# A change to a kernel

A Trainium2 kernel in raw Bass. Each change is traced through the code before it is run; then its result is given, and at the end why.

## The inputs

From the reference program:

~~~python
kernel_name = 'mk_adj_preln_d4_adj_r2_2c6823'
~~~

The reference program's inputs, by name, type and shape:

~~~text
x: float32 [4096, 256]
adj: float32 [4096, 4096]
L0_gnn_weightr: float32 [256, 256]
L0_gnn_weightd: float32 [256, 256]
L0_gnn_bias: float32 [256]
L1_gnn_W: float32 [256, 256]
L1_gnn_b: float32 [256]
L2_gnn_W: float32 [256, 256]
L2_gnn_b: float32 [256]
L3_gnn_W: float32 [256, 256]
L3_gnn_b: float32 [256]
~~~

## The kernel

This version passes the check below.

~~~python
import concourse.bass as bass
from concourse import mybir
from contextlib import ExitStack
P = 128
N = 4096
C = 256
T = N // P
KT = C // P
CHUNK = 512
CT = CHUNK // P
NCH = N // CHUNK
STREAMED = 3
STAGES = 3
BURST = 7
LENGTHS = (8, 10, 12, 14, 14, 14, 20, 21, 28, 28)
H_BOUND = C ** 0.5
G_SCALE = 2.0 ** 15 / H_BOUND
H_SCALE = 2.0 ** 10
LN_EPS = 1e-5
LEAK = 0.01
F32 = mybir.dt.float32
F16 = mybir.dt.float16
F8 = mybir.dt.float8e4
I32 = mybir.dt.int32
ALU = mybir.AluOpType
ACT = mybir.ActivationFunctionType
AX = mybir.AxisListType
def plan_partials():
    halves = [(ch, 0) for ch in range(STREAMED, NCH)] + [(ch, 1) for ch in reversed(range(STREAMED, NCH))]
    units = [(ch, c, n) for (ch, c), n in zip(halves[-len(LENGTHS):], LENGTHS)]
    bursts, u, at = [], 0, 0
    for j in range(T):
        there = 2 * (j // 2) + 2
        steps = []
        while len(steps) < BURST and u < len(units) and at < min(units[u][2], there):
            steps.append((u, at))
            at += 1
        if u < len(units) and at == units[u][2]:
            u, at = u + 1, 0
        bursts.append(steps)
    assert u == len(units)
    return units, bursts
def build(nc, x_in, adj, wr, wd, b0, w1t, b1, w2t, b2, w3, b3, out):
    ctx = ExitStack()
    with ctx:
        def sb(name, shape, dt):
            return ctx.enter_context(nc.sbuf_tensor(name, shape, dt))
        def sem(name):
            return ctx.enter_context(nc.semaphore(name))
        x_dram = nc.dram_tensor("x_between_layers", (N, C), F32, kind="Internal").ap()
        g_dram = nc.dram_tensor("g_next", (NCH, P, CT * 2 * C), F16, kind="Internal").ap()
        units, bursts = plan_partials()
        first_left = {(ch, c): n for ch, c, n in units}
        partial_dram = nc.dram_tensor("partial_sums", (len(units), P, CHUNK), F32, kind="Internal").ap()
        a8 = sb("a8", [P, T, N], F8)
        g = sb("g", [P, T, 2, C], F16)
        arena = sb("arena", [P, 4 * (N // 2)], F32)
        stage = arena[:, 0:STAGES * (N // 2)].rearrange("p (s n) -> p s n", s=STAGES)
        def part(first, words):
            return arena[:, first:first + words]
        CW = CT * C
        pooledT = part(0, 2 * CW).rearrange("p (b k n) -> p b k n", b=2, k=KT)
        pooled_parts = part(0, 2 * CW).bitcast(F16).rearrange("p (b s k n) -> p b s k n", b=2, s=2, k=KT)
        x = part(2 * CW, 2 * CW).rearrange("p (b t c) -> p b t c", b=2, t=CT)
        update = part(4 * CW, CW).rearrange("p (t c) -> p t c", t=CT)
        gfull = part(5 * CW, CW).rearrange("p (t c) -> p t c", t=CT)
        g_out = part(6 * CW, CW).bitcast(F16).rearrange("p (t s c) -> p t s c", t=CT, s=2)
        w_raw = part(4 * CW, 3 * KT * C).rearrange("p (l k n) -> p l k n", l=3, k=KT)
        partial_out = part(6 * CW, CW).rearrange("p (b n) -> p b n", b=2)
        partial_in = part(7 * CW, CW).rearrange("p (k n) -> p k n", k=KT)
        w_in_raw = part(7 * CW, 2 * KT * C).rearrange("p (w k n) -> p w k n", w=2, k=KT)
        diag = part(7 * CW, CW // 2).bitcast(F16).rearrange("p (b t n) -> p b t n", b=2, t=CT)
        odd_diag = part(7 * CW + CW // 2, CT * P).rearrange("p (t n) -> p t n", t=CT)
        slots = sb("slots", [P, 6, KT, C], F32)
        y0 = slots[:, 0]
        x_pairs = slots[:, 1:3]
        w_in = slots[:, 3:5].rearrange("p w k n -> p (w k n)").bitcast(F16) \
            .rearrange("p (w s k n) -> p w s k n", w=2, s=2, k=KT)
        hT = slots[:, 5].rearrange("p a c -> p (a c)").bitcast(F16) \
            .rearrange("p (s k b n) -> p s k b n", s=2, k=KT, b=2)
        w_proj = slots[:, 0:4].rearrange("p l k n -> p (l k n)").bitcast(F16) \
            .rearrange("p (l s k n) -> p l s k n", l=4, s=2, k=KT)
        bias = slots[:, 4:6].rearrange("p s a c -> p (s a) c")
        ident = sb("ident", [P, P], F32)
        rowsum = sb("rowsum", [P, T, 2], F32)
        deg1 = sb("deg1", [P, T], F32)
        deg = sb("deg", [P, T], F32)
        deg_bits = sb("deg_bits", [P, T], I32)
        deg_odd = sb("deg_odd", [P, T], F32)
        deg_even = sb("deg_even", [P, T], F32)
        dinv1 = sb("dinv1", [P, T], F32)
        dinv = sb("dinv", [P, T], F32)
        out_scale = sb("out_scale", [P, 4, T], F32)
        g_scale = sb("g_scale", [P, 4, T], F32)
        wmax_part = sb("wmax_part", [P, 1], F32)
        wmax = sb("wmax", [P, 2], F32)
        maxes_part = sb("maxes_part", [P, 4], F32)
        maxes = sb("maxes", [P, 4], F32)
        w_unit = sb("w_unit", [P, 2, 3], F32)
        pooled_unit = sb("pooled_unit", [P, 2], F32)
        stats = sb("stats", [P, CT, 6], F32)
        mv = sb("mv", [P, CT, 2], F32)
        radicand = sb("radicand", [P, CT], F32)
        root = sb("root", [P, CT], F32)
        y0_scale = sb("y0_scale", [P, 2], F32)
        ln_scale = sb("ln_scale", [P, CT], F32)
        ln_bias = sb("ln_bias", [P, CT], F32)
        newton_a = sb("newton_a", [P, T], F32)
        newton_b = sb("newton_b", [P, T], F32)
        bank = [ctx.enter_context(nc.psum_tensor(f"bank{k}", [P, CHUNK], F32)) for k in range(8)]
        def acc(ch):
            k = 2 * ((ch + 1) % 2)
            return bank[k], bank[k + 1]
        def acc_streamed(ch):
            return bank[2 * ch], bank[2 * ch + 1]
        def y_of(ch, q):
            return bank[4 + 2 * ((ch + 1) % 2) + q // 2][:, (q % 2) * C:(q % 2 + 1) * C]
        partial_bank, input_bank = bank[6], bank[7]
        w_in_loaded = sem("w_in_loaded")
        bias_in = sem("bias_in")
        proj_in = sem("proj_in")
        x_pair_in = [sem("x_pair_in0"), sem("x_pair_in1")]
        stage_in = [sem(f"stage_in{s}") for s in range(STAGES)]
        partial_copied = sem("partial_copied")
        partial_stored = [sem("partial_stored0"), sem("partial_stored1")]
        partial_loaded = sem("partial_loaded")
        partial_added = sem("partial_added")
        partial_summed = sem("partial_summed")
        x_in_sb = [sem("x_in_sb0"), sem("x_in_sb1")]
        x_stored = [sem("x_stored0"), sem("x_stored1")]
        g_spilled = sem("g_spilled")
        g_in = [sem(f"g_in{k}") for k in range(NCH)]
        ident_made = sem("ident_made")
        wmax_part_made = sem("wmax_part_made")
        wmax_made = sem("wmax_made")
        diag_added = sem("diag_added")
        a8_made = sem("a8_made")
        streamed = sem("streamed")
        h_made = sem("h_made")
        hT_done = sem("hT_done")
        hT_copied = sem("hT_copied")
        hT_low = sem("hT_low")
        w_in_made = sem("w_in_made")
        y0_done = sem("y0_done")
        g0_made = sem("g0_made")
        maxes_part_made = sem("maxes_part_made")
        maxes_made = sem("maxes_made")
        pooled_unit_made = sem("pooled_unit_made")
        w_proj_made = sem("w_proj_made")
        acc_done = sem("acc_done")
        group_used = sem("group_used")
        diag_patched = sem("diag_patched")
        pooled_made = sem("pooled_made")
        pooled_hi = sem("pooled_hi")
        pooled_lo = sem("pooled_lo")
        last_y_done = sem("last_y_done")
        last_x_made = sem("last_x_made")
        y_done = sem("y_done")
        y_read = sem("y_read")
        tanh_in = sem("tanh_in")
        tanh_done = sem("tanh_done")
        gfull_made = sem("gfull_made")
        ln_made = sem("ln_made")
        hi_made = sem("hi_made")
        g_made = sem("g_made")
        x_made = sem("x_made")
        odd_made = sem("odd_made")
        odd_diag_made = sem("odd_diag_made")
        diag_made = sem("diag_made")
        waits_past = sem("waits_past")
        dve_step = sem("dve_step")
        pool_step = sem("pool_step")
        block = ctx.enter_context(nc.Block())
        x_in_pairs = x_in.rearrange("(i b p) c -> i p b c", p=P, b=2)
        def chunks_of(a):
            return a.rearrange("(n t p) c -> n p t c", p=P, t=CT)
        def partials_up_to(ch):
            return sum(1 for uch, _, _ in units if uch <= ch)
        copied_behind = {j: [] for j in range(T)}
        for j, steps in enumerate(bursts):
            for u, at in steps:
                if at == units[u][2] - 1:
                    copied_behind[min(j + 3, T - 1)].append(u)
        def buffer_of(ch):
            return ch % 2 if ch < NCH - 1 else 0
        def wait_past(eng, sem_, value):
            eng.wait_ge(sem_, value)
            if not isinstance(value, int):
                eng.sem_inc(waits_past, 1)
        @block.sync
        def _(sp):
            sp.dma_start(x_pairs[:, 0], x_in_pairs[0]).then_inc(x_pair_in[0], 16)
            def load_blocks(m, blocks, first):
                for k in range(2 * blocks):
                    if not (first and k < STAGES):
                        sp.wait_ge(a8_made, m * 6 + (k + 1 - STAGES))
                    sp.dma_start(stage[:, k % STAGES, :],
                                 adj[bass.ds((m * 3 + k // 2) * P, P), (k % 2) * (N // 2):(k % 2 + 1) * (N // 2)]) \
                        .then_inc(stage_in[k % STAGES], 16)
                    if first and k == 0:
                        for i, w in enumerate((wr, wd)):
                            sp.dma_start(w_in_raw[:, i], w.rearrange("(k p) n -> p k n", p=P)).then_inc(w_in_loaded, 16)
                    if first and k == 1:
                        sp.dma_start(x_pairs[:, 1], x_in_pairs[1]).then_inc(x_pair_in[1], 16)
            load_blocks(0, 3, True)
            with nc.sync.Fori(1, T // 3) as m:
                load_blocks(m, 3, False)
            load_blocks(T // 3, T % 3, False)
            sp.wait_ge(a8_made, 2 * T)
            for k, w in enumerate((w1t, w2t, w3)):
                sp.dma_start(w_raw[:, k], w.rearrange("(k p) n -> p k n", p=P)).then_inc(proj_in, 16)
            for b in range(2):
                sp.dma_start(x[:, b], chunks_of(x_in)[b]).then_inc(x_in_sb[b], 16)
            sp.wait_ge(y0_done, T // 2)
            for l, b in enumerate((b0, b1, b2, b3)):
                sp.dma_start(bias[:, l, :], b.rearrange("(a c) -> a c", a=1).to_broadcast([P, C])) \
                    .then_inc(bias_in, 16)
            def after_chunk(layer, ch, b, src, src_ch):
                n = ch + layer * NCH
                sp.wait_ge(x_made, n + 1)
                sp.dma_start(chunks_of(x_dram if layer < 3 else out)[ch], x[:, b]).then_inc(x_stored[b], 16)
                if layer < 3:
                    sp.wait_ge(g_made, n + 1)
                    g_flat = g_out.rearrange("p t s c -> p (t s c)")
                    if isinstance(ch, int) and ch == NCH - 1:
                        sp.wait_ge(acc_done, (layer + 1) * NCH - STREAMED)
                        sp.dma_start(g[:, ch * CT:].rearrange("p t s c -> p (t s c)"), g_flat).then_inc(g_in[ch], 16)
                    else:
                        sp.dma_start(g_dram[ch], g_flat).then_inc(g_spilled, 16)
                if src is not None:
                    sp.wait_ge(x_stored[b], (ch - b) * 8 + (16 + layer * (NCH // 2) * 16))
                    sp.dma_start(x[:, b], chunks_of(src)[src_ch]).then_inc(x_in_sb[b], 16)
            for ch in range(NCH):
                after_chunk(0, ch, ch % 2, x_in if ch < NCH - 2 else x_dram, (ch + 2) % NCH)
            for layer in range(1, 4):
                src = x_dram
                with nc.sync.Fori(0, NCH // 2 - 1) as pair:
                    for b in range(2):
                        after_chunk(layer, pair * 2 + b, b, src, pair * 2 + (b + 2))
                for b in range(2 if layer < 3 else 1):
                    after_chunk(layer, NCH - 2 + b, b, x_dram if layer < 3 else None, b)
            for q in range(CT):
                sp.wait_ge(last_x_made, q + 1)
                sp.dma_start(chunks_of(out)[NCH - 1, :, q, :], x[:, 1, q, :]).then_inc(x_stored[1], 16)
            sp.wait_ge(x_stored[0], 16 * 4 * (NCH // 2))
            sp.wait_ge(x_stored[1], 16 * (4 * (NCH // 2) + CT - 1))
        @block.gpsimd
        def _(pool):
            pool.memset(ident[:, :], 0.0).then_inc(pool_step, 1)
            pool.wait_ge(pool_step, 1)
            pool.affine_select(out=ident[:, :], in_=ident[:, :], compare_op=ALU.not_equal, fill=1.0,
                               base=0, pattern=[[-1, P]], channel_multiplier=1).then_inc(ident_made, 1)
            pool.wait_ge(wmax_part_made, 1)
            pool.partition_all_reduce(wmax[:, 0:1], wmax_part[:, 0:1], P,
                                      bass.bass_isa.ReduceOp.max).then_inc(wmax_made, 1)
            pool.wait_ge(ident_made, 1)
            for j in range(T):
                pool.wait_ge(a8_made, 2 * j + 2)
                at = a8[:, j, j * P:(j + 1) * P]
                pool.tensor_tensor(at, at, ident[:, :], ALU.add, saturate=False).then_inc(diag_added, 1)
                if j == T - 1:
                    pool.wait_ge(maxes_part_made, 2)
                    pool.partition_all_reduce(maxes[:, :], maxes_part[:, :], P, bass.bass_isa.ReduceOp.max) \
                        .then_inc(maxes_made, 1)
                for u in copied_behind[j]:
                    pool.wait_ge(partial_copied, u + 1)
                    pool.dma_start(partial_dram[u], partial_out[:, u % 2, :]).then_inc(partial_stored[u % 2], 16)
            def load_partials(ch):
                for u, (uch, c, _) in enumerate(units):
                    if uch == ch:
                        pool.wait_ge(partial_stored[u % 2], 16 * (u // 2 + 1))
                        pool.dma_start(partial_in[:, c, :], partial_dram[u]).then_inc(partial_loaded, 16)
            def add_partials(ch):
                pool.wait_ge(partial_loaded, 16 * partials_up_to(ch))
                pool.wait_ge(pooled_made, 2 * (ch + 1))
                for c in range(KT):
                    if (ch, c) in first_left:
                        at = pooledT[:, buffer_of(ch), c, :]
                        pool.tensor_tensor(at, at, partial_in[:, c, :], ALU.add).then_inc(partial_added, 1)
                if ch + 1 < NCH:
                    pool.wait_ge(partial_added, partials_up_to(ch))
                    load_partials(ch + 1)
            def patch_diagonal(layer, ch):
                if layer == 0 and ch < STREAMED:
                    pool.wait_ge(streamed, T)
                else:
                    pool.wait_ge(acc_done, layer * NCH + ch + 1 - STREAMED)
                if layer == 2:
                    pool.tensor_tensor(odd_diag[:, :, :], ident.rearrange("p (a n) -> p a n", a=1).to_broadcast([P, CT, P]),
                                       deg_odd[:, ch * CT:(ch + 1) * CT].rearrange("p (t a) -> p t a", a=1)
                                       .to_broadcast([P, CT, P]), ALU.mult).then_inc(odd_diag_made, 1)
                    pool.wait_ge(odd_diag_made, ch + 1)
                for q in range(CT):
                    at = a8[:, ch * CT + q, (ch * CT + q) * P:(ch * CT + q + 1) * P]
                    last = pool.tensor_tensor(at, at, odd_diag[:, q, :] if layer == 2 else ident[:, :],
                                              ALU.subtract if layer == 0 else ALU.add, saturate=False)
                    if layer == 2 and q == CT - 1:
                        last.then_inc(diag_patched, 1)
                        pool.wait_ge(diag_patched, 2 * NCH + ch + 1)
                        return
                last.then_inc(diag_patched, 1)
            def bring_back(layer, k):
                group = g[:, k * CT:(k + 1) * CT].rearrange("p t s c -> p (t s c)")
                pool.wait_ge(group_used, layer * (NCH - 1) + k + 1)
                pool.wait_ge(g_spilled, 16 * (layer * (NCH - 1) + k + 1))
                pool.dma_start(group, g_dram[k]).then_inc(g_in[k], 16)
            load_partials(STREAMED)
            pool.wait_ge(odd_made, 1)
            for layer in range(3):
                for ch in range(NCH - 1):
                    if layer == 0 and ch >= STREAMED:
                        add_partials(ch)
                    patch_diagonal(layer, ch)
                for k in range(NCH - 1):
                    if layer == 0 and k == NCH - 3:
                        add_partials(NCH - 1)
                    bring_back(layer, k)
                patch_diagonal(layer, NCH - 1)
        @block.tensor
        def _(pe):
            def transpose_h(i):
                pe.wait_ge(h_made, i + 1)
                for k in range(KT):
                    for b in range(2):
                        last = nc.tensor.transpose(input_bank[:, (k * 2 + b) * P:(k * 2 + b + 1) * P],
                                                   x_pairs[:, i % 2, b, k * P:(k + 1) * P], ident[:, :])
                last.then_inc(hT_done, 1)
            def input_product(i):
                pe.wait_ge(hT_low, i + 1)
                for b in range(2):
                    for k in range(KT):
                        for h, w in ((0, 0), (0, 1), (1, 0)):
                            last = nc.tensor.matmul(input_bank[:, b * C:(b + 1) * C], hT[:, h, k, b, :],
                                                    w_in[:, i // (T // 4), w, k, :],
                                                    start=(k == 0 and h + w == 0), stop=(k == KT - 1 and h == 1))
                last.then_inc(y0_done, 1)
            def pool_half(bank_, ch, c, j, first, last):
                for s in range(2):
                    done = nc.tensor.matmul(bank_[:, :], g[:, j, s, c * P:(c + 1) * P],
                                            a8[:, j, ch * CHUNK:(ch + 1) * CHUNK],
                                            start=(first and s == 0), stop=(last and s == 1))
                return done
            def pool_block(banks, ch, j, last_block=True):
                for c in range(KT):
                    done = pool_half(banks[c], ch, c, j, j == 0, last_block and j == T - 1)
                return done
            def partial_burst(steps):
                for u, j in steps:
                    ch, c, n = units[u]
                    if j == 0 and u > 0:
                        pe.wait_ge(partial_copied, u)
                    done = pool_half(partial_bank, ch, c, j, j == 0, j == n - 1)
                    if j == n - 1:
                        done.then_inc(partial_summed, 1)
            pe.wait_ge(ident_made, 1)
            transpose_h(0)
            pe.wait_ge(w_in_made, 1)
            input_product(0)
            for i in range(T // 2):
                pe.wait_ge(g0_made, i + 1)
                if i + 1 < T // 2:
                    transpose_h(i + 1)
                for b in range(2):
                    j = 2 * i + b
                    pe.wait_ge(diag_added, j + 1)
                    for ch in range(STREAMED):
                        last = pool_block(acc_streamed(ch), ch, j)
                    last.then_inc(streamed, 1)
                    partial_burst(bursts[j])
                    if b == 0 and i + 1 < T // 2:
                        input_product(i + 1)
            def early(ch):
                return min(first_left.get((ch, c), 0) for c in range(KT)) + 10
            def pool_chunk(layer, ch, n, before, diagonal):
                if layer is not None:
                    wait_past(pe, diag_patched, (layer - 1) * NCH + (ch + 1))
                last_of_layer = ch == NCH - 1
                done, groups = None, 0
                for j in range(T):
                    if layer is not None and j % CT == 0:
                        wait_past(pe, g_in[j // CT], layer * 16)
                    if layer is None:
                        for c in range(KT):
                            first = first_left.get((ch, c), 0)
                            if j >= first:
                                done = pool_half(acc(ch)[c], ch, c, j, j == first, j == T - 1)
                    else:
                        done = pool_block(acc(ch), ch, j, last_block=not diagonal)
                    passed = (j + 1) // CT
                    if last_of_layer and done is not None and groups < passed < NCH and not diagonal:
                        done.then_inc(group_used, passed - groups)
                        groups = passed
                    for at, step in before:
                        if j == at:
                            step()
                if diagonal:
                    for q in range(CT):
                        for c in range(KT):
                            for s in range(2):
                                done = nc.tensor.matmul(
                                    acc(ch)[c][:, q * P:(q + 1) * P],
                                    g[:, ch * CT + q, s, c * P:(c + 1) * P], diag[:, ch % 2, q, :],
                                    start=False, stop=(q == CT - 1 and s == 1))
                done.then_inc(acc_done, 1)
            def project_tile(y, q, k, parity, weights):
                for p, w in ((0, 0), (0, 1), (1, 0)):
                    done = nc.tensor.matmul(y, pooled_parts[:, parity, p, k, q * P:(q + 1) * P], weights[:, w, k, :],
                                            start=(k == 0 and p + w == 0), stop=(k == KT - 1 and p == 1))
                return done
            def project(ch, n, weights):
                pe.wait_ge(pooled_lo, n * 2 - (2 * NCH - 4))
                pe.wait_ge(y_read, n - 1)
                for q in range(CT):
                    for k in range(KT):
                        done = project_tile(y_of(ch, q), q, k, ch % 2, weights)
                done.then_inc(y_done, 1)
            def untranspose(ch):
                pe.wait_ge(pooled_made, ch * 2 + 2)
                if ch >= STREAMED:
                    pe.wait_ge(partial_added, partials_up_to(ch))
                if ch == 0:
                    pe.wait_ge(partial_copied, len(units))
                if ch == 1:
                    pe.wait_ge(pooled_made, 2 * STREAMED)
                if ch >= 2:
                    pe.wait_ge(y_read, ch - 1)
                for q in range(CT):
                    for k in range(KT):
                        done = nc.tensor.transpose(y_of(ch, q)[:, k * P:(k + 1) * P],
                                                   pooledT[:, buffer_of(ch), k, q * P:(q + 1) * P], ident[:, :])
                done.then_inc(y_done, 1)
            for ch in range(STREAMED, NCH):
                if ch == STREAMED:
                    pe.wait_ge(pooled_made, 2)
                    before = [(2, lambda: untranspose(0)), (8, lambda: untranspose(1)),
                              (16, lambda: untranspose(2))]
                    pool_chunk(None, ch, None, before, False)
                else:
                    pool_chunk(None, ch, ch, [(early(ch), lambda: untranspose(ch - 1))], False)
            def pool_layer(layer, diagonal):
                for ch in range(NCH):
                    n = layer * NCH + ch
                    w = w_proj[:, layer - 1] if ch == 0 else w_proj[:, layer]
                    before = [(3 if ch > 0 else 6, lambda: project(ch - 1, n - 1, w))]
                    if diagonal:
                        before.append((T - 1, lambda: pe.wait_ge(diag_made, ch + 1)))
                    pool_chunk(layer, ch, n, before, diagonal)
            pe.wait_ge(w_proj_made, 1)
            with nc.tensor.Fori(1, 3) as layer:
                pool_layer(layer, False)
            pool_layer(3, True)
            pe.wait_ge(y_read, 4 * NCH - 1)
            pe.wait_ge(pooled_lo, 2 * 3 * NCH + 1)
            for q in range(CT):
                project_tile(bank[4 + q][:, 0:C], q, 0, (NCH - 1) % 2, w_proj[:, 3])
            pe.wait_ge(pooled_lo, 2 * 3 * NCH + 2)
            for q in range(CT):
                done = project_tile(bank[4 + q][:, 0:C], q, 1, (NCH - 1) % 2, w_proj[:, 3])
                done.then_inc(last_y_done, 1)
        @block.scalar
        def _(act):
            def convert(j):
                for h in range(2):
                    k = 2 * j + h
                    act.wait_ge(stage_in[k % STAGES], 16 * (k // STAGES + 1))
                    nc.scalar.activation(a8[:, j, h * (N // 2):(h + 1) * (N // 2)], stage[:, k % STAGES, :],
                                         ACT.Copy, accum_out=rowsum[:, j, h:h + 1], saturate=False) \
                        .then_inc(a8_made, 1)
            def copy_hT(i):
                act.wait_ge(hT_done, i + 1)
                if i > 0:
                    act.wait_ge(y0_done, i)
                nc.scalar.activation(hT[:, 0].rearrange("p k b n -> p (k b n)"), input_bank[:, :], ACT.Relu) \
                    .then_inc(hT_copied, 1)
                if i + 2 < T // 2:
                    act.dma_start(x_pairs[:, i % 2], x_in_pairs[i + 2]).then_inc(x_pair_in[i % 2], 16)
            for j in range(T):
                convert(j)
                if j == 0:
                    copy_hT(0)
                for u in copied_behind[j]:
                    act.wait_ge(partial_summed, u + 1)
                    if u >= 2:
                        act.wait_ge(partial_stored[u % 2], 16 * (u // 2))
                    nc.scalar.copy(partial_out[:, u % 2, :], partial_bank[:, :]).then_inc(partial_copied, 1)
                if j % 2 == 0 and j > 0:
                    copy_hT(j // 2)
            act.wait_ge(streamed, T)
            for ch in range(STREAMED):
                if ch == 2:
                    act.wait_ge(y_done, 1)
                for c in range(KT):
                    nc.scalar.copy(pooledT[:, ch % 2, c, :], acc_streamed(ch)[c][:, :]).then_inc(pooled_made, 1)
            def copy_pooled(ch):
                act.wait_ge(acc_done, ch - (STREAMED - 1))
                act.wait_ge(y_done, ch if ch == NCH - 1 else ch - 1)
                for c in range(KT):
                    nc.scalar.copy(pooledT[:, buffer_of(ch), c, :], acc(ch)[c][:, :]).then_inc(pooled_made, 1)
            def pooled_high(parity, n, src=None):
                act.wait_ge(y_done, n - 1)
                for c in range(KT):
                    nc.scalar.activation(pooled_parts[:, parity, 0, c, :], src[c] if src else acc(parity)[c][:, :],
                                         ACT.Copy, scale=pooled_unit[:, 1:2]).then_inc(pooled_hi, 1)
            def g_hi(layer, n):
                if layer == 3:
                    return
                if layer == 2:
                    act.wait_ge(tanh_in, n - (2 * NCH - 1))
                    nc.scalar.activation(update[:, :, :], update[:, :, :], ACT.Tanh).then_inc(tanh_done, 1)
                if layer == 0 and n < NCH - 1:
                    act.wait_ge(ln_made, n + 1)
                    for q in range(CT):
                        last = nc.scalar.activation(gfull[:, q, :], x[:, n % 2, q, :], ACT.Relu,
                                                    bias=ln_bias[:, q:q + 1], scale=ln_scale[:, q:q + 1])
                    last.then_inc(gfull_made, 1)
                act.wait_ge(gfull_made, n + 1)
                if layer > 0 or not isinstance(n, int) or n > 0:
                    act.wait_ge(g_spilled, n * 16 - layer * 16)
                nc.scalar.activation(g_out[:, :, 0, :], gfull[:, :, :], ACT.Relu).then_inc(hi_made, 1)
            for b in range(2):
                act.wait_ge(partial_stored[b], 16 * ((len(units) + 1 - b) // 2))
            copied_after = {0: 3, 1: 4, 2: 5, 4: 6, 5: 7}
            for ch in range(NCH):
                if ch == NCH - 2:
                    act.wait_ge(pooled_unit_made, 1)
                    act.wait_ge(partial_added, len(units))
                    pooled_high((NCH - 1) % 2, NCH - 1, [pooledT[:, buffer_of(NCH - 1), c, :] for c in range(KT)])
                g_hi(0, ch)
                if ch in copied_after:
                    copy_pooled(copied_after[ch])
            for layer in range(1, 4):
                if layer < 3:
                    act.wait_ge(g_in[NCH - 1], 16 * layer)
                with nc.scalar.Fori(0, NCH // 2) as pair:
                    for b in range(2):
                        n = pair * 2 + (layer * NCH + b)
                        act.wait_ge(acc_done, n - (STREAMED - 1))
                        pooled_high(b, n)
                        g_hi(layer, n)
        @block.vector
        def _(dve):
            class Steps:
                def __init__(self):
                    self.base, self.taken = 0, 0
                def after(self, ins, before_norm=False):
                    ins.then_inc(dve_step, 1)
                    self.taken += 1
                    if before_norm:
                        wait_past(dve, dve_step, self.base + self.taken)
                    else:
                        dve.wait_ge(dve_step, self.base + self.taken)
                def loop(self, start, stop, body, per_pass):
                    total = self.base + self.taken
                    with nc.vector.Fori(start, stop) as i:
                        self.base = (i - start) * per_pass + total
                        self.taken = 0
                        body(i)
                        assert self.taken == per_pass, (self.taken, per_pass)
                    self.base = 0
                    self.taken = total + per_pass * (stop - start)
            st = Steps()
            after = st.after
            V = nc.vector
            def rsqrt(dst, src, a, b):
                after(V.tensor_scalar(a.bitcast(I32), src.bitcast(I32), 1, None, ALU.logical_shift_right))
                after(V.tensor_scalar(dst.bitcast(I32), a.bitcast(I32), -1.0, float(0x5f3759df),
                                      ALU.mult, ALU.add))
                for _ in range(3):
                    after(V.tensor_tensor(a, dst, dst, ALU.mult))
                    after(V.scalar_tensor_tensor(b, a, -0.5, src, ALU.mult, ALU.mult))
                    after(V.scalar_tensor_tensor(dst, b, 1.5, dst, ALU.add, ALU.mult))
            RSQRT_STEPS = 11
            def norm_stats(tiles, n, var_out, factor=1.0):
                for q in range(n):
                    last = V.bn_stats(stats[:, q, :], tiles[:, q, :])
                after(last, before_norm=True)
                for q in range(n):
                    last = V.bn_aggr(mv[:, q, :], stats[:, q, :])
                after(last)
                after(V.tensor_scalar(var_out, mv[:, 0:n, 1], LN_EPS, factor, ALU.add, ALU.mult))
            def pair_step(i, parity, norm, weigh):
                if norm:
                    tiles = x_pairs[:, parity]
                    wait_past(dve, x_pair_in[parity], (i - parity) * 8 + 16)
                    norm_stats(tiles, 2, radicand[:, 2:4], H_SCALE ** -2)
                if weigh:
                    dve.wait_ge(hT_copied, i)
                    V.scalar_tensor_tensor(hT[:, 1].rearrange("p k b n -> p (k b n)"), input_bank[:, :], 0.0,
                                           hT[:, 0].rearrange("p k b n -> p (k b n)"), ALU.max, ALU.subtract) \
                        .then_inc(hT_low, 1)
                if weigh:
                    cols = bass.ds((i - 1) * 2, 2)
                    dve.wait_ge(a8_made, i * 4)
                    after(V.scalar_tensor_tensor(radicand[:, 0:2], rowsum[:, cols, 0], 1.0, rowsum[:, cols, 1],
                                                 ALU.add, ALU.add))
                    V.tensor_copy(deg1[:, cols], radicand[:, 0:2])
                used = slice(0 if weigh else 2, 4 if norm else 2)
                rsqrt(root[:, used], radicand[:, used], newton_a[:, used], newton_b[:, used])
                if norm:
                    for b in range(2):
                        last = V.tensor_scalar(tiles[:, b, :], tiles[:, b, :], mv[:, b, 0:1],
                                               root[:, 2 + b:3 + b], ALU.subtract, ALU.mult)
                    last.then_inc(h_made, 1)
                if weigh:
                    V.tensor_copy(dinv1[:, cols], root[:, 0:2])
                    after(V.tensor_scalar(y0_scale[:, :], root[:, 0:2], 2.0 / C / H_SCALE, None, ALU.mult))
                    dve.wait_ge(y0_done, i)
                    for b in range(2):
                        last = V.tensor_scalar(y0[:, b, :], input_bank[:, b * C:(b + 1) * C],
                                               y0_scale[:, b:b + 1], None, ALU.mult)
                    after(last)
                    pair = g[:, cols]
                    after(V.tensor_copy(pair[:, :, 0, :], y0[:, :, :]))
                    V.tensor_tensor(pair[:, :, 1, :], y0[:, :, :], pair[:, :, 0, :], ALU.subtract) \
                        .then_inc(g0_made, 1)
                    dve.wait_ge(g0_made, i)
            pair_step(0, 0, True, False)
            dve.wait_ge(w_in_loaded, 16 * 2)
            V.tensor_reduce(wmax_part[:, 0:1], w_in_raw.rearrange("p w k n -> p (w k n)"), AX.X, ALU.max,
                            apply_absolute_value=True).then_inc(wmax_part_made, 1)
            dve.wait_ge(wmax_made, 1)
            after(V.tensor_scalar(wmax[:, 0:1], wmax[:, 0:1], C * 2.0 ** -15, 1e-30, ALU.mult, ALU.max))
            after(V.reciprocal(wmax[:, 1:2], wmax[:, 0:1]))
            after(V.tensor_scalar(wmax[:, 1:2], wmax[:, 1:2], C / 2, None, ALU.mult))
            after(V.tensor_scalar(w_in[:, :, 0], w_in_raw[:, :], wmax[:, 1:2], None, ALU.mult))
            V.scalar_tensor_tensor(w_in[:, :, 1], w_in_raw[:, :], wmax[:, 1:2], w_in[:, :, 0],
                                   ALU.mult, ALU.subtract).then_inc(w_in_made, 1)
            dve.wait_ge(h_made, 1)
            pair_step(1, 1, True, True)
            st.loop(1, T // 4, lambda m: [pair_step(m * 2 + b, b, True, True) for b in range(2)],
                    2 * (3 + 1 + RSQRT_STEPS + 3))
            pair_step(T // 2, 0, False, True)
            after(V.tensor_scalar(deg[:, :], deg1[:, :], -1.0, 1.0, ALU.add, ALU.max))
            V.tensor_reduce(maxes_part[:, 3:4], deg[:, :], AX.X, ALU.max).then_inc(maxes_part_made, 1)
            dve.wait_ge(proj_in, 16 * 3)
            V.tensor_reduce(maxes_part[:, 0:3], w_raw.rearrange("p l k n -> p l (k n)"), AX.X, ALU.max,
                            apply_absolute_value=True).then_inc(maxes_part_made, 1)
            V.tensor_scalar(out_scale[:, 0, :], dinv1[:, :], wmax[:, 0:1], None, ALU.mult)
            rsqrt(dinv[:, :], deg[:, :], newton_a[:, :], newton_b[:, :])
            V.tensor_scalar(out_scale[:, 1, :], dinv[:, :], 1.0 / G_SCALE, None, ALU.mult)
            V.tensor_scalar(out_scale[:, 2, :], dinv1[:, :], 1.0 / G_SCALE, None, ALU.mult)
            after(V.reciprocal(newton_a[:, :], deg[:, :]))
            V.tensor_scalar(out_scale[:, 3, :], newton_a[:, :], 1.0 / G_SCALE, None, ALU.mult)
            V.tensor_scalar(g_scale[:, 1, :], dinv[:, :], G_SCALE, None, ALU.mult)
            V.tensor_scalar(g_scale[:, 2, :], dinv1[:, :], G_SCALE, None, ALU.mult)
            V.memset(g_scale[:, 3, :], G_SCALE)
            after(V.tensor_copy(deg_bits[:, :], deg[:, :]))
            after(V.tensor_scalar(deg_bits[:, :], deg_bits[:, :], 1, None, ALU.bitwise_and))
            V.tensor_copy(deg_odd[:, :], deg_bits[:, :]).then_inc(odd_made, 1)
            dve.wait_ge(odd_made, 1)
            after(V.tensor_tensor(deg_even[:, :], deg[:, :], deg_odd[:, :], ALU.subtract))
            after(V.memset(w_proj[:, 0], 0.0))
            for k in range(KT):
                V.tensor_copy(w_proj[:, 0, 0, k, k * P:(k + 1) * P], ident[:, :])
            dve.wait_ge(maxes_made, 1)
            V.tensor_scalar(w_unit[:, 0, :], maxes[:, 0:3], 2.0 ** -14, 1e-30, ALU.mult, ALU.max)
            after(V.tensor_scalar(pooled_unit[:, 0:1], maxes[:, 3:4], 1.0, 2.0, ALU.add, ALU.mult))
            V.reciprocal(pooled_unit[:, 1:2], pooled_unit[:, 0:1]).then_inc(pooled_unit_made, 1)
            after(V.reciprocal(w_unit[:, 1, :], w_unit[:, 0, :]))
            for l in range(3):
                V.tensor_scalar(out_scale[:, l + 1, :], out_scale[:, l + 1, :], w_unit[:, 0, l:l + 1],
                                pooled_unit[:, 0:1], ALU.mult, ALU.mult)
                last = V.tensor_scalar(w_proj[:, l + 1, 0], w_raw[:, l], w_unit[:, 1, l:l + 1], None, ALU.mult)
            V.tensor_scalar(out_scale[:, 0, T - CT:], out_scale[:, 0, T - CT:], pooled_unit[:, 0:1], None, ALU.mult)
            after(last)
            for l in range(3):
                last = V.scalar_tensor_tensor(w_proj[:, l + 1, 1], w_raw[:, l], w_unit[:, 1, l:l + 1],
                                              w_proj[:, l + 1, 0], ALU.mult, ALU.subtract)
            last.then_inc(w_proj_made, 1)
            dve.wait_ge(w_proj_made, 1)
            dve.wait_ge(bias_in, 16 * 4)
            def make_diag(ch, parity):
                for q in range(CT):
                    last = V.tensor_scalar(diag[:, parity, q, :], ident[:, :],
                                           deg_even[:, bass.ds(ch * CT + q, 1)], None, ALU.mult)
                last.then_inc(diag_made, 1)
            def scale_y(layer, ch, parity):
                n = ch + layer * NCH
                dve.wait_ge(y_done, n + 1)
                for q in range(CT):
                    last = V.scalar_tensor_tensor(update[:, q, :], y_of(parity, q),
                                                  out_scale[:, layer, bass.ds(ch * CT + q, 1)],
                                                  bias[:, layer, :], ALU.mult, ALU.add)
                last.then_inc(y_read, 1)
                dve.wait_ge(y_read, n + 1)
                if layer == 0:
                    after(V.scalar_tensor_tensor(update[:, :, :], update[:, :, :], LEAK, update[:, :, :],
                                                 ALU.mult, ALU.max))
            def new_x(layer, ch, parity):
                n = ch + layer * NCH
                xs = x[:, parity]
                if layer == 2:
                    V.tensor_copy(stats[:, 0, 0:1], update[:, CT - 1, 0:1]).then_inc(tanh_in, 1)
                    dve.wait_ge(tanh_done, ch + 1)
                dve.wait_ge(x_in_sb[parity], (n - parity) * 8 + 16)
                if layer == 3:
                    V.scalar_tensor_tensor(xs, update[:, :, :], 0.0, xs, ALU.max, ALU.add).then_inc(x_made, 1)
                    dve.wait_ge(x_made, n + 1)
                    return
                V.tensor_tensor(xs, update[:, :, :], xs, ALU.add).then_inc(x_made, 1)
                wait_past(dve, x_made, n + 1)
                norm_stats(xs, CT, radicand[:, 0:CT])
                rsqrt(root[:, 0:CT], radicand[:, 0:CT], newton_a[:, 0:CT], newton_b[:, 0:CT])
                after(V.tensor_tensor(ln_scale[:, :], root[:, 0:CT], g_scale[:, layer + 1, bass.ds(ch * CT, CT)],
                                      ALU.mult))
                if layer == 0 and ch < NCH - 1:
                    V.scalar_tensor_tensor(ln_bias[:, :], mv[:, :, 0], -1.0, ln_scale[:, :],
                                           ALU.mult, ALU.mult).then_inc(ln_made, 1)
                    return
                for q in range(CT):
                    last = V.tensor_scalar(gfull[:, q, :], xs[:, q, :], mv[:, q, 0:1],
                                           ln_scale[:, q:q + 1], ALU.subtract, ALU.mult)
                last.then_inc(gfull_made, 1)
            def g_lo(layer, ch):
                n = ch + layer * NCH
                dve.wait_ge(gfull_made, n + 1)
                dve.wait_ge(hi_made, n + 1)
                V.scalar_tensor_tensor(g_out[:, :, 1, :], gfull[:, :, :], 0.0, g_out[:, :, 0, :],
                                       ALU.max, ALU.subtract).then_inc(g_made, 1)
                dve.wait_ge(g_made, n + 1)
            def pooled_low(ch, parity, n, src=None):
                for c in range(KT):
                    dve.wait_ge(pooled_hi, n * 2 - (2 * NCH - 3 - c))
                    V.scalar_tensor_tensor(pooled_parts[:, parity, 1, c, :], src[c] if src else acc(ch)[c][:, :],
                                           pooled_unit[:, 1:2], pooled_parts[:, parity, 0, c, :],
                                           ALU.mult, ALU.subtract).then_inc(pooled_lo, 1)
            def finish(layer, ch, parity):
                pooled_low(parity, parity, ch + layer * NCH)
                scale_y(layer, ch, parity)
                new_x(layer, ch, parity)
                if layer < 3:
                    g_lo(layer, ch)
            scale_y(0, 0, 0)
            for ch in range(NCH):
                new_x(0, ch, ch % 2)
                if ch + 2 < NCH:
                    scale_y(0, ch + 1, (ch + 1) % 2)
                if ch + 2 == NCH:
                    pooled_low(ch + 1, (ch + 1) % 2, ch + 1, [pooledT[:, buffer_of(ch + 1), c, :] for c in range(KT)])
                g_lo(0, ch)
                if ch + 2 == NCH:
                    scale_y(0, ch + 1, (ch + 1) % 2)
            norm_steps = 3 + RSQRT_STEPS + 1
            finish_steps = [None, norm_steps, norm_steps, 0]
            for layer in range(1, 4):
                def pair_of_chunks(pair):
                    for b in range(2):
                        ch = pair * 2 + b
                        if layer == 3:
                            dve.wait_ge(acc_done, ch + (3 * NCH + 1 - STREAMED))
                        finish(layer, ch, b)
                        if layer == 3:
                            make_diag_ahead(ch, b)
                def make_diag_ahead(ch, b):
                    make_diag(ch + 2, b)
                if layer < 3:
                    st.loop(0, NCH // 2, pair_of_chunks, 2 * finish_steps[layer])
                else:
                    for b in range(2):
                        make_diag(b, b)
                    st.loop(0, NCH // 2 - 1, pair_of_chunks, 0)
                    finish(3, NCH - 2, 0)
            pooled_low(NCH - 1, (NCH - 1) % 2, 4 * NCH - 1)
            dve.wait_ge(x_in_sb[1], 16 * 4 * (NCH // 2))
            for q in range(CT):
                dve.wait_ge(last_y_done, q + 1)
                after(V.scalar_tensor_tensor(update[:, q, :], bank[4 + q][:, 0:C],
                                             out_scale[:, 3, T - CT + q:T - CT + q + 1], bias[:, 3, :],
                                             ALU.mult, ALU.add))
                V.scalar_tensor_tensor(x[:, 1, q, :], update[:, q, :], 0.0, x[:, 1, q, :], ALU.max, ALU.add) \
                    .then_inc(last_x_made, 1)
_INS = ["x", "adj", "L0_gnn_weightr", "L0_gnn_weightd", "L0_gnn_bias", "L1_gnn_W", "L1_gnn_b",
        "L2_gnn_W", "L2_gnn_b", "L3_gnn_W", "L3_gnn_b"]
def kernel(**inputs):
    import numpy as _np
    import concourse.bacc as _bacc
    from concourse import mybir as _mybir
    from concourse.bass_utils import run_bass_kernel_spmd as _run
    nc = _bacc.Bacc("TRN2", target_bir_lowering=False, num_devices=1)
    arrays, args = {}, []
    for name in _INS:
        a = _np.asarray(inputs[name])
        if name in ("L1_gnn_W", "L2_gnn_W"):
            a = a.T
        a = _np.ascontiguousarray(a)
        arrays[f"in_{name}"] = a
        args.append(nc.dram_tensor(f"in_{name}", a.shape, _mybir.dt.from_np(a.dtype), kind="ExternalInput").ap())
    out = nc.dram_tensor("out", (4096, 256), _mybir.dt.float32, kind="ExternalOutput").ap()
    build(nc, *args, out)
    r = _run(nc, [arrays], core_ids=[0])
    return r.results[0]["out"]
~~~

## The check

Each version is built for the chip and then run in the instruction-level simulator with its race detector on. The run must end, and the outputs must be finite and agree with the reference within bounds. A version can fail by a data race, a semaphore race, a deadlock, NaN or inf, wrong values, a read of memory that it has not written, or a refusal by the build. The simulator fills memory that was never written with NaN and refuses most reads of bytes that still belong to an earlier tile.

## Change 1, to the kernel above

~~~diff
--- before.py
+++ after.py
@@ -12,7 +12,7 @@
 STREAMED = 3
 STAGES = 3
 BURST = 7
-LENGTHS = (8, 10, 12, 14, 14, 14, 20, 21, 28, 28)
+LENGTHS = (6, 8, 10, 12, 14, 14, 20, 24, 28, 28)
 H_BOUND = C ** 0.5
 G_SCALE = 2.0 ** 15 / H_BOUND
 H_SCALE = 2.0 ** 10
~~~

### Trace

1. The diff has one hunk: `LENGTHS` goes from (8,10,12,14,14,14,20,21,28,28) to (6,8,10,12,14,14,20,24,28,28). It feeds `plan_partials`, hence `bursts`, `copied_behind`, `first_left` and `early`. The lengths also decide which blocks of `a8` and `g` are read into `bank6` during conversion, and which are left for `pool_chunk(None, ...)`.

2. Units, from `halves`: u0 (3,0) 6; u1 (4,0) 8; u2 (5,0) 10; u3 (6,0) 12; u4 (7,0) 14; u5 (7,1) 14; u6 (6,1) 20; u7 (5,1) 24; u8 (4,1) 28; u9 (3,1) 28. There are still ten, so `partial_dram` and the counts from `partials_up_to` keep their shape.

3. Bursts run by hand, with `there = 2*(j//2)+2`. u0 takes 2, 2, 2 steps at j=0, 2, 4 and ends at 4. u1 takes 6 at j=5 and 2 at j=6. u2 ends at 8, u3 at 10, u4 at 12, u5 at 14. u6 takes 7, 7, 4, 2 at j=15..18. u7 takes 7, 7, 7 at j=19, 20, 21 (blocks 0..20) and blocks 21, 22, 23 at j=22 (`there` = 24). u8 ends at 26 and u9 at 30. `assert u == len(units)` holds.

4. Can the earlier copies deadlock? u1 starts at j=5 with `pe.wait_ge(partial_copied, u)`, and u0's copy follows `convert(7)`. Before it, ACT runs `copy_hT(3)`, needing `hT_done` 4 and `y0_done` 3. PE issues `input_product(2)` at i=1, after burst 2, and `transpose_h(3)` at the start of i=2, ahead of burst 5, so both are met. Every unit now ends at an even j and its copy comes at j+3 (31 for the last), giving the same pattern. u2's copy after `convert(11)` needs `partial_stored[0]` 16, from the Pool store at j=7. No cycle arises.

5. Are the `g` blocks read by a burst written? Burst j=2i+b reads at most block 2i+1, and `pe.wait_ge(g0_made, i + 1)` covers that pair. DVE raises that count after `dve.wait_ge(a8_made, i * 4)` in pair_step(i+1), so the ACT conversion of row 2i+1 is covered too.

6. Is the diagonal addition covered? Pool writes `at = a8[:, j, j * P:(j + 1) * P]` and increments `diag_added`. PE does only `pe.wait_ge(diag_added, j + 1)` before burst j. At even j=2i a burst may read row 2i+1, whose diagonal addition is not waited for. This matters only if the unit's chunk contains that row's diagonal, that is, ch == row // 4.

7. Each unit against that condition. u0 to u5 stop at or before row 13, while u0's chunk 3 has diagonals in rows 12..15 and u0 stops at 5; chunks 4..7 have theirs from row 16 up. u6 (chunk 6, rows 24..27) stops at 19. u8 (chunk 4, rows 16..19) reads those at j=25, and u9 (rows 12..15) at j=28, all long after `diag_added`. u7 is chunk 5, with diagonals in rows 20..23. Row 20 is read at j=21 behind `diag_added` 22, and rows 21 and 22 at j=22 behind `diag_added` 23. Row 23 is also read at j=22, but needs 24.

8. The bytes: that matmul reads `a8[:, 23, 2560:3072]`, and Pool's add for j=23 reads and writes `a8[:, 23, 2944:3072]`. They overlap in 128 columns. With the old length 21, u7's last row was 20, so row 23 was never in a burst.

9. Does another wait order them? `g0_made` 12 shows `a8_made` 48, which is exactly what releases Pool's add of row 23, so it permits both and orders neither. The `partial_copied` 7 wait at j=19 is for u6, copied after `convert(21)`. `transpose_h(12)` waits on `h_made`, a DVE count; `input_product(12)` comes after burst 22. None carries Pool's row 23 completion. The next `diag_added` 24 wait is at j=23, after the read. In the other direction, Pool's add waits only for `a8_made` 48, never for this matmul. The engines are independent and synchronize only through semaphores, as the Trainium skill says in its architecture overview.

10. Remaining places. In layer 0, `first_left` for chunk 5 is (10, 24), and the resumed sum starts there with `start`. Chunk 3 now starts at row 6 in `bank0`, freed by `pooled_made` 2. `early` gives 18, 20, 22, 24 for chunks 4..7, all inside `range(T)`. Chunk 7 stays at 14 and 14, so `group_used` is unchanged. `untranspose` and `add_partials` keep their counts.

11. The schedule ends and the shapes build. The one fault is an unordered PE read against Pool's write of the row 23 diagonal block, present in the wait graph on every schedule. A lost identity in the sum would be only its possible consequence, so the race is expected to be met first.

Verdict before the run: it fails with a data race (chance of passing: 4 in 100).

### Result

The version failed with a data race.

~~~text
RaceCondition: Single-core race (core 0)
READ(a8) without proper synchronization with prior op WRITE(a8) which is Pool instruction #41, but this READ is only synchronized with Pool instructions through #40.
Prior Instruction I-474 :  PL TensorTensor wait:S[a8_made]>=48 out=[dt.float8e4@a8_set+97152:[[131072, 128], [1, 128]]] in=[dt.float8e4@a8_set+97152:[[131072, 128], [1, 128]], dt.float32@ident_set:[[128, 128], [1, 128]]] op=AluOpType.add  update:S[diag_added]++1
Current Instruction I-1508 :  PE Matmult out=[dt.float32@bank6_set:[[512, 128], [1, 512]]] in=[dt.float8e4@a8_set+96768:[[131072, 128], [1, 512]], dt.float16@g_set+11904:[[16384, 128], [1, 128]]] start_tensor_calc=False stop_tensor_calc=False tile_size=(128, 128) tile_position=(0, 0) 
~~~

## Trying a fix

Steps 7 and 8 found this fault: `a8_set+96768` in I-1508 is `a8[:, 23, 2560:3072]`, read into `bank6`, and `a8_set+97152` in I-474 is Pool's diagonal add of row 23. The repair must make that matmul wait for `diag_added` 24.

~~~diff
--- before.py
+++ after.py
@@ -348,4 +348,6 @@
                 for u, j in steps:
                     ch, c, n = units[u]
+                    if j // CT == ch:
+                        pe.wait_ge(diag_added, j + 1)
                     if j == 0 and u > 0:
                         pe.wait_ge(partial_copied, u)
~~~

Every burst step whose row has its diagonal in the unit's chunk now waits for that row's Pool add, so row 23 waits for `diag_added` 24; the new lengths stay. The risk is a deadlock at burst 22. `g0_made` 12 already implies `a8_made` 48, and Pool's last store before row 23 is u6's, whose sum ended in burst 18, so the wait can be met. Rows 12 to 20 need counts already reached. A second, hidden fault is the remaining risk. Chance of passing: 92 in 100.

The patched version passed the check.

The run confirms that the row 23 read is now ordered and that the wait ends; it does not test each wait alone, and the patched version was not run on a chip. The patch cures the fault and keeps all ten new lengths. It gives up the overlap of burst 22's last matmuls with Pool's row 23 add. Of the twelve steps that meet `j // CT == ch`, eleven had already reached their count.

## Why change 1 failed

A burst at even j may read one row past j, while PE has waited for `diag_added` only up to j + 1. Before the change, u7 had 21 rows and ended at row 20; u8 and u9 read row 23 in other chunks, away from its diagonal. The rule that engines synchronize only through semaphores is the one step 9 cites. A chip could read the diagonal without its added identity, or while it is being written.

The trace in hindsight. The forecast was right; steps 7 to 9 decided it. Step 7 is false where it says "u9 (rows 12..15) at j=28": with seven rows per burst from j=27, burst 28 holds rows 7..13, so rows 12 and 13 fall there and rows 14 and 15 at j=29. Both are still long after their adds. Step 8 is false where it says that with the old length "row 23 was never in a burst": u8 and u9 have 28 rows there too and read row 23, but in chunks 4 and 3, where its diagonal does not lie. The pass of the patched version, which keeps the new lengths, settles for the simulator step 4's question about deadlock and step 10's claims about the resumed sums.

To carry over. When a schedule table decides which rows a burst reads ahead, compare each row with the count awaited for every writer of it; here only a row one past the burst index whose diagonal lies in the unit's own chunk is exposed.
